# A change to a kernel

A Trainium2 kernel in raw Bass. Each change is traced through the code before it is run; then its result is given, and at the end why.

## The inputs

From the reference program:

~~~python
kernel_name = 'mk_prb_d1_jaxref_r8_fd708a'
_drawn_inputs = setup_inputs
def setup_inputs(seed: int=0):
    np.random.seed(seed)
    _w = jnp.asarray
    def _L0_attn_setup():
        import jax, jax.numpy as jnp
        import numpy as np
        N_HEADS = 16
        LOCAL_WINDOW = 64
        ROPE_BASE = 10000.0
        def _rotate_half(x):
            x1 = x[..., 0::2]
            x2 = x[..., 1::2]
            return jnp.stack((-x2, x1), axis=-1).reshape(x.shape)
        def _rope_cache(T, hd, dtype):
            half = hd // 2
            inv_freq = 1.0 / ROPE_BASE ** (jnp.arange(half, dtype=dtype) / half)
            t = jnp.arange(T, dtype=dtype)
            freqs = t[:, None] * inv_freq[None, :]
            cos = jnp.repeat(jnp.cos(freqs), 2, axis=-1)
            sin = jnp.repeat(jnp.sin(freqs), 2, axis=-1)
            return (cos, sin)
        key = jax.random.key(seed)
        k1, k2, k3, k4 = jax.random.split(key, 4)
        B, T, C = (2, 256, 128)
        x = jax.random.normal(k1, (B, T, C), dtype=jnp.float32)
        Wqkv = jax.random.normal(k2, (3 * C, C), dtype=jnp.float32) * 0.02
        Wproj = jax.random.normal(k3, (C, C), dtype=jnp.float32) * 0.02
        bproj = jax.random.normal(k4, (C,), dtype=jnp.float32) * 0.02
        return {'x': x, 'Wqkv': Wqkv, 'Wproj': Wproj, 'bproj': bproj}
    _L0_attn_in = _L0_attn_setup()
    def _L0_ffn_setup():
        import jax, jax.numpy as jnp
        import numpy as np
        NUM_EXPERTS = 8
        TOP_K = 2
        D = 128
        H = 4 * D
        B, S = (4, 256)
        key = jax.random.key(seed)
        ks = jax.random.split(key, 8)
        s = 0.02
        return {'x': jax.random.normal(ks[0], (B, S, D), dtype=jnp.float32), 'gate_w': jax.random.normal(ks[1], (NUM_EXPERTS, D), dtype=jnp.float32) * s, 'gate_b': jnp.zeros((NUM_EXPERTS,), dtype=jnp.float32), 'w1': jax.random.normal(ks[2], (NUM_EXPERTS, D, H), dtype=jnp.float32) * s, 'b1': jnp.zeros((NUM_EXPERTS, H), dtype=jnp.float32), 'w2': jax.random.normal(ks[3], (NUM_EXPERTS, H, D), dtype=jnp.float32) * s, 'b2': jnp.zeros((NUM_EXPERTS, D), dtype=jnp.float32)}
    _L0_ffn_in = _L0_ffn_setup()
    _d = {'L0_attn_x': _L0_attn_in['x'], 'L0_attn_Wqkv': _L0_attn_in['Wqkv'], 'L0_attn_Wproj': _L0_attn_in['Wproj'], 'L0_attn_bproj': _L0_attn_in['bproj'], 'L0_ffn_gate_w': _L0_ffn_in['gate_w'], 'L0_ffn_gate_b': _L0_ffn_in['gate_b'], 'L0_ffn_w1': _L0_ffn_in['w1'], 'L0_ffn_b1': _L0_ffn_in['b1'], 'L0_ffn_w2': _L0_ffn_in['w2'], 'L0_ffn_b2': _L0_ffn_in['b2']}
    _x0 = _d['L0_attn_x']
    _d['L0_attn_x'] = jax.random.normal(jax.random.fold_in(jax.random.key(seed), 1), (32, 256, 128), dtype=_x0.dtype)
    del _x0
    return _d
def setup_inputs(seed=0):
    import zlib
    import numpy as np
    out = dict(_drawn_inputs(seed))
    spreads = {'L0_ffn_gate_b': (0.0, 0.1), 'L0_ffn_b1': (0.0, 0.48), 'L0_ffn_b2': (0.0, 0.1)}
    factors = {'L0_attn_Wqkv': 6.39, 'L0_attn_Wproj': 6.27, 'L0_attn_bproj': 2.773}
    for name, (base, spread) in spreads.items():
        noise = np.random.default_rng([zlib.crc32(name.encode()), seed]).standard_normal(out[name].shape)
        drawn = base * np.exp(spread * noise) if base else spread * noise
        out[name] = jnp.asarray(drawn.astype(out[name].dtype))
    for name, factor in factors.items():
        out[name] = (out[name] * factor).astype(out[name].dtype)
    return out
~~~

## The kernel

This version passes the check below. Parts that the changes do not touch are left out, as marked.

~~~python
import concourse.bass as bass
from concourse import mybir
from contextlib import ExitStack
NT = 64
NP = 32
NU = 4 * NP
NE = 8
SL = 256
NS = 64 + 7
CUT = 26
# ... lines 11 to 40 stand in the diff
            order.extend([("etr", 0), ("etr", 1), ("up", 0)])
            for i in range(NS):
                if i + 3 < NS:
                    order.extend([("eload", i + 3), ("wload", i + 3)])
                if i + 2 < NS:
                    order.append(("etr", i + 2))
                if i + 1 < NS:
                    order.append(("up", i + 1))
# ... lines 49 to 77 stand in the diff
        k = q - (4 * CUT + 2)
        for n in pieces(k):
            order.append(("fetch", n))
# ... lines 81 to 87 left out
def attention_moe_kernel(nc, x, wqkv, wproj, bproj, gate_w, gate_b, w1, b1, w2, b2, cf, cb, out):
# ... lines 89 to 94 left out
    P = 128
    F = 512
    NEG = -3.0e38
    EPS = 1e-5
    SCALE = 8.0 ** -0.5
# ... lines 100 to 107 stand in the diff
        def sb(name, shape, dt=f32):
            return ctx.enter_context(nc.sbuf_tensor(name, shape, dt))
        xr = sb("xr", [P, NT, P])
# ... lines 111 to 123 stand in the diff
        iota8 = cf_s[:, 1152:1160]
        starts = cf_s[:, 1160:1160 + NS]
# ... lines 126 to 136 stand in the diff
        nb = sb("nb", [P, NT])
        rs = sb("rs", [P, NT])
# ... lines 139 to 141 left out
        rr = sb("rr", [P, 2, 512])
# ... lines 143 to 153 stand in the diff
        yT = sb("yT", [P, 256])
# ... lines 155 to 173 stand in the diff
        ix = sb("ix", [P, NT])
        pe_ = sb("pe_", [P, NT])
        pw = sb("pw", [P, 2, NT])
# ... lines 177 to 185 left out
        ps = ctx.enter_context(nc.psum_tensor("ps", [P, 8, 512], f32))
# ... lines 187 to 192 stand in the diff
        d_r = [semaphore(f"d_r{i}") for i in range(NQ)]
        d_m = [semaphore(f"d_m{i}") for i in range(2)]
        d_v = [semaphore(f"d_v{i}") for i in range(2)]
        d_e = [semaphore(f"d_e{i}") for i in range(4)]
        d_ew = [semaphore(f"d_ew{i}") for i in range(NW)]
# ... lines 198 to 205 stand in the diff
            "init", "bnstats", "stat", "norm", "xn", "gate", "route", "slots"))
        v_rb, v_rc, v_rr, v_mx, v_ms, v_rd, v_ys, v_att = (semaphore("v_" + n) for n in (
# ... lines 208 to 215 stand in the diff
        block = ctx.enter_context(nc.Block())
        LOADS_C = 3 * 16
# ... lines 218 to 232 stand in the diff
            return ap.unsqueeze(1).broadcast_to((P, NT, NE))
        def b8(ap):
            return ap.unsqueeze(2).broadcast_to((P, NT, NE))
        def qk_rows(i, g, n, s, hh, c0, w):
# ... lines 237 to 246 stand in the diff
                    e.wait_ge(p_lo, b + 1)
# ... lines 248 to 278 left out
                elif what == "wload":
                    i = a[0]
# ... lines 281 to 286 stand in the diff
                    e.dma_start(w1b[:, s, :], w1[bass.ds(v, 1), :, :].rearrange("a p f -> p (a f)")).then_inc(
# ... lines 288 to 298 stand in the diff
                    e.dma_start(b2b[:, s, :], b2[bass.ds(v, 1), :].broadcast_to((P, P))).then_inc(d_ew[s], 16)
# ... lines 300 to 308 left out
                elif what == "store":
# ... lines 310 to 312 left out
                    e.dma_start(ov_[:, 2 * b:2 * b + 2, :], xr[:, 2 * b:2 * b + 2, :]).then_inc(d_o, 16)
            e.wait_ge(d_o, 16 * NP)
        @block.tensor
        def _(e):
# ... lines 317 to 357 stand in the diff
                        k = e.matmul(ps[:, 5, t * 256:(t + 1) * 256], xnT[:, c0:c0 + P], wq_s[:, 0:256], start=True,
                                     stop=True, skip_group_check=True)
                    k.then_inc(e_qk, 1)
                    b5 = [(v_rb, b + 1)]
                elif what == "turn_qk":
                    b = a[0]
                    e.wait_ge(v_rc, b + 1)
                    for sem, v in b6:
                        e.wait_ge(sem, v)
                    for t in range(2):
                        for i in range(2):
                            k = e.transpose(ps[:, 6, i * 256 + t * P:i * 256 + (t + 1) * P],
# ... lines 370 to 386 stand in the diff
                    e.wait_ge(p_cb, 1)
# ... lines 388 to 406 left out
                elif what == "turn_m":
# ... lines 408 to 412 left out
                    b5 = [(a_mt, b + 1)]
                elif what == "scoresT":
                    b, t, c = a[0] // 4, a[0] // 2 % 2, a[0] % 2
                    s = b % NQ
                    e.wait_ge(d_m[b % 2], 32 * (b // 2 + 1))
# ... lines 418 to 425 stand in the diff
                    for blk in range(2) if t == 0 else (None,):
# ... lines 427 to 437 left out
                    for h4 in range(4):
                        hh = 2 * h4 + c
                        for q0, w0, m in ((0, 0, P),) if t == 0 else ((128, 64, 64), (192, 128, 64)):
                            for g in range(2):
                                k = e.matmul(ps[:, 2 + g, h4 * P + q0 % P:h4 * P + q0 % P + m],
                                             qk_rows(1, g, 51, s, hh, w0, P), qk_rows(0, g, 51, s, hh, q0, m),
                                             start=False, stop=True, skip_group_check=True)
                    k.then_inc(e_st, 1)
                elif what == "pv":
# ... lines 447 to 454 stand in the diff
                        for q0, w, n in ((0, 0, P),) if t == 0 else ((0, 1, 64), (64, 2, 64)):
                            for j in range(4):
                                o0 = t * 256 + g * P + q0
                                i0 = (4 * g + j) * P + q0
                                k = e.matmul(ps[32 * j:32 * j + 32, 4, o0:o0 + n],
                                             V[:, b % NV, w, 4 * g + j, 16 * c:16 * c + 32],
                                             PT[:, a[0] % 2, i0:i0 + n], start=t + c + g == 0, stop=c == 1,
                                             skip_group_check=True)
                    k.then_inc(e_pv, 1)
                    if a[0] % 4 == 3:
                        b4 = [(a_os, b + 1)]
                elif what == "turn_o":
# ... lines 467 to 473 left out
                    b7 = [(v_ys, b + 1)]
                elif what == "turn_y":
# ... lines 476 to 480 left out
                    b7 = [(a_yt, b + 1)]
                elif what == "proj":
# ... lines 483 to 489 left out
                    b7 = [(v_att, b + 1)]
                elif what == "etr":
# ... lines 492 to 495 left out
                    for j in range(2):
                        k = e.transpose(ps[:, 7, j * P:(j + 1) * P], xs[:, i % 4, j, 0:P], identf)
                    k.then_inc(e_xs, 1)
                    b7 = [(v_xs, i + 1)]
# ... lines 500 to 506 stand in the diff
                        e.wait_ge(*((v_mx, SC0) if s == 0 else (a_exp, ST0)))
# ... lines 508 to 514 stand in the diff
                elif what == "down":
# ... lines 516 to 521 left out
                    for j in range(2):
                        for c in range(4):
                            k = e.matmul(ps[:, bk, j * P:(j + 1) * P], hb[:, s, c, j * P:(j + 1) * P],
                                         w2b[:, i % NW, c * P:(c + 1) * P], start=c == 0, stop=c == 3,
                                         skip_group_check=True)
                    k.then_inc(e_dn, 1)
                    if s:
                        b5 = [(v_y, 3 * i + 1)]
                    else:
                        b4 = [(v_y, 3 * i + 1)]
        @block.vector
# ... lines 533 to 538 stand in the diff
                    e.wait_ge(d_x[g], 16)
                    for u in range(GR[g], GR[g + 1] + 1):
# ... lines 541 to 547 left out
                elif what == "norm":
                    g = a[0]
                    u0, u1 = GR[g], GR[g + 1]
                    y, a_, b_ = nw[:, 0, u0:u1], nw[:, 1, u0:u1], rs[:, u0:u1]
# ... lines 552 to 554 left out
                    e.wait_ge(v_nrm, nrm)
                    e.tensor_scalar(y.bitcast(i32), a_.bitcast(i32), 1, None, ALU.logical_shift_right).then_inc(v_nrm, 1)
                    nrm += 1
                    e.wait_ge(v_nrm, nrm)
# ... lines 559 to 565 stand in the diff
                        e.tensor_tensor(y, b_, b_, ALU.mult).then_inc(v_nrm, 1)
                        e.wait_ge(v_nrm, nrm + 1)
                        e.tensor_tensor(y, y, a_, ALU.mult).then_inc(v_nrm, 1)
                        e.wait_ge(v_nrm, nrm + 2)
                        e.tensor_scalar(y, y, -0.5, 1.5, ALU.mult, ALU.add).then_inc(v_nrm, 1)
                        e.wait_ge(v_nrm, nrm + 3)
                        e.tensor_tensor(b_, b_, y, ALU.mult).then_inc(v_nrm, 1)
                        nrm += 4
                    e.wait_ge(v_nrm, nrm)
# ... lines 575 to 592 stand in the diff
                        e.reduce_max(m1[:], v3(G), AX.X).then_inc(v_rt, 1)
                        e.wait_ge(v_rt, 2)
                        e.tensor_tensor(v3(t1), v3(G), b8(m1[:]), ALU.is_equal).then_inc(v_rt, 1)
# ... lines 596 to 615 left out
                    elif part == 3:
# ... lines 617 to 621 left out
                        e.wait_ge(v_rt, 12)
# ... lines 623 to 629 stand in the diff
                        e.reciprocal(pw[:, 0, :], m1[:]).then_inc(v_rt, 1)
                        e.wait_ge(v_rt, 16)
                        e.tensor_tensor(pw[:, 1, :], pe_[:], pw[:, 0, :], ALU.mult).then_inc(v_rt, 1)
# ... lines 633 to 647 stand in the diff
                        e.tensor_copy(c8[:, 1, :].bitcast(i32), c8[:, 0, :]).then_inc(v_rt, 1)
# ... lines 649 to 652 left out
                        e.tensor_scalar(c8[:, 3, :], c8[:, 2, :].bitcast(i32), float(SL), None, ALU.mult).then_inc(v_rt, 1)
# ... lines 654 to 660 stand in the diff
                        e.wait_ge(v_rt, 25)
                        k = e.tensor_tensor(t1[:], t1[:], tot[:], ALU.subtract)
# ... lines 663 to 782 left out
                elif what == "combine":
# ... lines 784 to 787 left out
                    e.tensor_tensor(xr[:, 2 * b:2 * b + 2, :], xr[:, 2 * b:2 * b + 2, :], gy[:, a[0] % NF, :, 0, :],
                                    ALU.add).then_inc(v_cmb, 1)
# ... lines 790 to 800 stand in the diff
            for n in range(NQ):
                for g in range(2):
                    e.dma_start(QK[64 * g + 48:64 * g + 51, n, 1, :].rearrange("p (r c) -> p r c", c=P),
                                onesb[0:3, :].unsqueeze(1).broadcast_to((3, 16, P))).then_inc(d_one, 16)
# ... lines 805 to 819 stand in the diff
                elif what == "hi":
                    b = a[0]
                    e.wait_ge(e_qt, b + 1)
                    if b >= 2:
                        e.wait_ge(d_w[(b - 2) % 3], 96 * ((b - 2) // 3 + 1))
                    e.activation(sp[:, b % 2, :, 0, :], ps[:, 6, :].rearrange("p (a t) -> p a t", a=2),
                                 ACT.Copy).then_inc(a_hi, 1)
                elif what == "mid":
                    b = a[0]
# ... lines 829 to 843 stand in the diff
                    e.wait_ge(e_mt, b + 1)
                    if b >= 2:
                        e.wait_ge(d_v[s2], 16 * (b // 2))
                    e.activation(mT[:, s2, :], ps[0:96, 5, 0:64].bitcast(bf16), ACT.Copy).then_inc(a_mt, 1)
# ... lines 848 to 880 left out
                elif what == "up":
# ... lines 882 to 885 left out
                    for c in range(4):
                        e.wait_ge(e_up, 2 * i + c // 2 + 1)
                        e.activation(hb[:, s, c, :], ps[:, 2 * s + c // 2, (c % 2) * SL:(c % 2 + 1) * SL], ACT.Gelu,
                                     bias=b1b[:, i % NW, c:c + 1]).then_inc(a_gel, 1)
        @block.gpsimd
# ... lines 891 to 909 stand in the diff
                        e.tensor_tensor(y, y, a_, ALU.mult).then_inc(p_nrm, 1)
                        e.wait_ge(p_nrm, k + 2)
                        e.tensor_scalar(y, y, -0.5, 1.5, ALU.mult, ALU.add).then_inc(p_nrm, 1)
# ... lines 913 to 915 left out
                        e.wait_ge(p_nrm, k)
                    e.tensor_tensor(n1, n2, b_, ALU.mult).then_inc(p_nrm, 1)
                    e.wait_ge(p_nrm, k + 1)
# ... lines 919 to 926 stand in the diff
                    b = a[0]
                    e.wait_ge(v_rr, b + 1)
                    e.wait_ge(a_mid, b + 1)
                    e.tensor_tensor(sp[:, b % 2, :, 2, :], rr[:, b % 2, :].rearrange("p (a t) -> p a t", a=2),
                                    sp[:, b % 2, :, 1, :], ALU.subtract).then_inc(p_lo, 1)
                elif what == "scatter":
                    u, n, unit_ = a
                    if u == 0:
# ... lines 935 to 943 stand in the diff
                                         in_=xn[:, u, :], in_offset=None).then_inc(d_sc[n], 16)
# ... lines 945 to 960 left out
def _constants():
# ... lines 962 to 969 left out
    S = np.repeat(sin[:, d // 2] * sign, 16, axis=1)
    C = np.concatenate([C, C], 1).reshape(2, 128, 256).transpose(1, 0, 2).reshape(128, 512)
    S = np.concatenate([S, S], 1).reshape(2, 128, 256).transpose(1, 0, 2).reshape(128, 512)
# ... lines 973 to 979 left out
    row, col = r[:, None] % 64, r[None, :] % 64
    behind = np.where(col < row, bad, 0.0)
    ahead = np.where(col > row, bad, 0.0)
    own = r[None, :] < 64
# ... lines 984 to 990 stand in the diff
# ... lines 991 to 997 left out
    cf, cb = _constants()
# ... lines 999 to 1010 left out
~~~

## The check

Each version is built for the chip and then run in the instruction-level simulator with its race detector on. The run must end, and the outputs must be finite and agree with the reference within bounds. A version can fail by a data race, a semaphore race, a deadlock, NaN or inf, wrong values, a read of memory that it has not written, or a refusal by the build. The simulator fills memory that was never written with NaN and refuses most reads of bytes that still belong to an earlier tile.

## Change 1, to the kernel above

~~~diff
--- before.py
+++ after.py
@@ -11,30 +11,57 @@
 NW = 4
 NV = 2
 NQ = 4
-GR = (0, 4, 8, 16, 24, 32, 40, 48, 56, 64)
+GR = (0,) + tuple(range(4, NT + 1, 6))
+BT = (0, 2) + tuple(range(4, NT + 1, 3))
 NG = len(GR) - 1
+NB = len(BT) - 1
 W = 132
 ROW0 = 2 + NS * SL
 NZ = 22
 NF = 16
 AHEAD = 10
 FIRST = -22
+ROUTE = 18
 def schedule():
-    order = [("stats", 0), ("norm", 0), ("turn", 0), ("stats", 1), ("norm", 1), ("turn", 1)]
-    first = ((), (("turn_o", -5),), (), (("proj", -7),))
-    middle = ((("add", 20), ("vevac", 0), ("mput", 4), ("out", -4), ("residual", -8)),
-              (("hi", 19), ("norm_y", -5), ("mget", 3)), (("rest", 18), ("msplit", 6), ("yT", -6)),
-              (("rope", 21), ("mid", 17)))
-    late = ((("turn_qk", 20), ("lo", 16)), (("turn_y", -5), ("write", 15)), (("qk", 22),),
-            (("load", 13), ("turn_m", 5), ("values", 1)))
+    order = [("stats", 0), ("norm", 0), ("turn", 0), ("xt", 0), ("turn", 1), ("xt", 1), ("vg", 0), ("vput", 0), ("vstore", 0),
+             ("stats", 1), ("norm", 1), ("vg", 1), ("vput", 1), ("vstore", 1), ("apply", 1)]
+    middle = ((("add", 20), ("mput", 4), ("out", -4), ("residual", -8)), (("hi", 19), ("mget", 3)),
+              (("rest", 18), ("norm_y", -6)), (("rope", 21), ("yT", -7), ("mid", 17)))
+    late = ((("turn_qk", 20), ("lo", 16)), (("turn_o", -5), ("msplit", 7), ("write", 15), ("vload", 3)),
+            (("qk", 22), ("turn_y", -6)), (("load", 13), ("proj", -7), ("turn_m", 5)))
+    def norm_middle(q):
+        i, k = divmod(q - FIRST, 4)
+        for n, what in ((2 * i + 2, ("", "xt", "vput", "")[k]), (2 * i + 3, ("", "", "", "xt")[k]),
+                        (2 * i + 1, ("vput", "", "", "")[k])):
+            if what and 2 <= n < NB:
+                order.append((what, n))
+        if q == ROUTE + 5 or q == ROUTE + 6:
+            order.append(("route", q - ROUTE - 1))
+    def norm_late(q):
+        i, k = divmod(q - FIRST, 4)
+        for n, what in ((2 * i + 2, ("turn", "vg", "vstore", "")[k]), (2 * i + 3, ("", "", "turn", "vg")[k]),
+                        (2 * i + 1, ("vstore", "", "", "")[k])):
+            if what and 2 <= n < NB:
+                order.append((what, n))
+        if k == 1 and i + 2 < NG:
+            order.extend([("stats", i + 2), ("norm", i + 2)])
+        if k == 2 and i + 2 < NG:
+            order.append(("apply", i + 2))
+        if (q - FIRST) % 2 == 0 and 4 + (q - FIRST) // 2 < NG:
+            order.append(("xload", 4 + (q - FIRST) // 2))
+        if q - FIRST in (4, 5, 6):
+            order.append(("bias", q - FIRST - 4))
+        if q == ROUTE + 4 or q == ROUTE + 5:
+            order.append(("count", q - ROUTE - 4))
+        if ROUTE <= q < ROUTE + 4 or ROUTE + 7 <= q < ROUTE + 10:
+            order.append(("route", q - ROUTE - (q > ROUTE + 3)))
     def put(stages, q):
         order.extend((what, (q + d) // 4) for what, d in stages[q % 4] if 0 <= (q + d) // 4 < NP)
     def pieces(k):
         return [k] if 0 <= k < 10 else [n for n in (2 * k - 10, 2 * k - 9) if n < NP] if k >= 10 else []
     moved = 0
-    routed = 2 * (NG - 2) + 1 + 8 + FIRST
+    routed = ROUTE + 10
     for q in range(FIRST, NU + 12):
-        j = q - FIRST
         if q == 4 * CUT + 1:
             for i in range(3):
                 order.extend([("eload", i), ("wload", i)])
@@ -49,29 +76,16 @@
                 order.append(("down", i))
         if 0 <= q < NU:
             order.append(("scoresT", q))
-        put(first, q)
         if 0 <= q - 1 < NU:
             order.append(("pv", q - 1))
+        norm_middle(q)
         put(middle, q)
         if 0 <= q + AHEAD < NU:
             order.append(("scores", q + AHEAD))
         put(late, q)
-        g = j // 2 + 2
-        if g < NG and j % 2 == 0:
-            order.extend([("stats", g), ("norm", g)])
-        if g < NG and j % 2 == 1:
-            order.append(("apply", g))
-        if j % 2 == 0 and 0 <= g - 1 < NG:
-            if g - 1 >= 2:
-                order.append(("turn", g - 1))
-                order.append(("gates", g - 1))
-            else:
-                order.extend([("gates", 0), ("gates", 1)])
-        if 3 <= j < 3 + NZ:
-            order.append(("clear", j - 3))
-        r = q - routed + 8
-        if 0 <= r < 8:
-            order.append(("route", r))
+        norm_late(q)
+        if 0 <= q - FIRST - 6 < NZ:
+            order.append(("clear", q - FIRST - 6))
         while moved < 2 * NT and moved * (4 * CUT - routed) < 2 * NT * (q - routed):
             order.append(("scatter", moved // 2, moved % 2, q + AHEAD))
             moved += 1
@@ -100,8 +114,10 @@
     ORDER = schedule()
     SC0, ST0 = 4 * CUT + 1 + AHEAD, 4 * CUT + 1
     Dst = [nc.dram_tensor(f"stack_{i}", (2, 6, P, 256), bf16).ap() for i in range(3)]
+    Vd = nc.dram_tensor("values", (NT * P, 384), f32).ap()
     Md = nc.dram_tensor("maxima", (2, 3 * 32, P), bf16).ap()
     Xs = nc.dram_tensor("slots_x", (NS * SL, W), f32).ap()
+    b1t = nc.dram_tensor("bias_1", (NE, P, 4), f32).ap()
     Ys = nc.dram_tensor("chosen_y", (ROW0 + 2 * NT * 128, P), f32).ap()
     ctx = ExitStack()
     with ctx:
@@ -111,13 +127,14 @@
         xflat = sb("xn", [P, NT * W])
         xn = xflat[:].rearrange("p (t c) -> p t c", c=W)
         xnT = sb("xnT", [P, NT * P])
-        wq_s = sb("wq_s", [P, 384])
+        wq_s = sb("wq_s", [P, 256])
+        wv_s = sb("wv_s", [P, NE, 17])
         wp_s = sb("wp_s", [P, P])
         gw_s = sb("gw_s", [P, NE])
         bp_s = sb("bp_s", [P, P])
         gb_s = sb("gb_s", [P, NE])
         cf_s = sb("cf_s", [P, 128 + 1024 + 8 + NS + NT + 2 * NS])
-        cb_s = sb("cb_s", [P, 7 * 128], bf16)
+        cb_s = sb("cb_s", [P, 6 * 128], bf16)
         identf = cf_s[:, 0:128]
         cosT = cf_s[:, 128:640]
         sinT = cf_s[:, 640:1152]
@@ -126,11 +143,11 @@
         first_row = cf_s[:, 1160 + NS:1160 + NS + NT]
         spare = cf_s[:, 1160 + NS + NT:].rearrange("p (i a) -> p i a", a=2)
         identb = cb_s[:, 0:128]
-        unit = cb_s[:, 256:384]
-        win = cb_s[:, 384:512]
-        win0 = cb_s[:, 512:640]
-        upper = cb_s[:, 640:768]
-        onesb = cb_s[:, 768:896]
+        unit = cb_s[:, 128:256]
+        win = cb_s[:, 256:384]
+        win0 = cb_s[:, 384:512]
+        upper = cb_s[:, 512:640]
+        onesb = cb_s[:, 640:768]
         bst = sb("bst", [P, 4, 6])
         mv = sb("mv", [P, NT, 2])
         nw = sb("nw", [P, 2, NT])
@@ -143,11 +160,13 @@
         sp = sb("sp", [P, 2, 2, 3, 256], bf16)
         QK = sb("QK", [P, NQ, 2, 8 * 256], bf16)
         V = sb("V", [P, NV, 3, 8, 48])
+        Vt = sb("Vt", [P, 2, 3, 8, 48])
         mx = sb("mx", [P, 2, 32])
         mr = sb("mr", [P, 2, 32])
         ms = sb("ms", [P, 2, 96], bf16)
         mT = sb("mT", [96, 2, P], bf16)
         PT = sb("PT", [P, 2, 1024])
+        b1r = PT[0:NE, 1, 0:512]
         Os = sb("Os", [P, 512])
         rd = sb("rd", [P, 32])
         ys = sb("ys", [P, 256])
@@ -155,19 +174,20 @@
         wv_ = xflat[:, 0:1024 * NW].rearrange("p (n a c) -> p n a c", n=NW, a=2)
         w1b, w2b = wv_[:, :, 0, :], wv_[:, :, 1, :]
         b1b = sb("b1b", [P, NW, 4])
+        b1s = sb("b1s", [P, NE, 4])
         b2b = xflat[:, 4096:4608].rearrange("p (n c) -> p n c", n=NW)
-        tmp = sb("tmp", [P, 4, F])
         xs = xflat[:, 4608:4608 + 8 * W].rearrange("p (n a c) -> p n a c", n=4, a=2)
         xsT = xflat[:, 5664:6432].rearrange("p (n c) -> p n c", n=3)
         hb = sb("hb", [P, 2, 4, SL])
         yb = xflat[:, 6432:7456].rearrange("p (n a c) -> p n a c", n=4, a=2)
         gy = xflat[:, 0:NF * 512].rearrange("p (n t a c) -> p n t a c", n=NF, t=2, a=2)
         G = sb("G", [P, NT * NE])
-        t1, t2, tot, inc_ = (tmp[:, i, :] for i in range(4))
+        t1, t2, tot, inc_ = (Vt[:].rearrange("p a t n s -> p (a t n s)")[:, F * i:F * (i + 1)] for i in range(4))
         zer = hb[:, 0, :, :].rearrange("p a b -> p (a b)")
         oh1 = hb[:, 1, 0:2, :].rearrange("p a b -> p (a b)")
         oh2 = hb[:, 1, 2:4, :].rearrange("p a b -> p (a b)")
-        cb_f = hb[:, 1, :, :].rearrange("p a b -> p (a b)")[:, 0:896]
+        wv_f = PT[:, 1, 512:640]
+        cb_f = hb[:, 1, :, :].rearrange("p a b -> p (a b)")[:, 0:768]
         Mb = sb("Mb", [P, NT * NE], bf16)
         m1 = sb("m1", [P, NT])
         m2 = sb("m2", [P, NT])
@@ -187,6 +207,9 @@
         def semaphore(name):
             return ctx.enter_context(nc.semaphore(name))
         d_i, d_q, d_c, d_k, d_z = (semaphore(n) for n in ("d_i", "d_q", "d_c", "d_k", "d_z"))
+        d_vs = [semaphore(f"d_vs{i}") for i in range(2)]
+        d_vl = [semaphore(f"d_vl{i}") for i in range(NV)]
+        d_b, d_bt, e_bt, a_bt, v_wv = (semaphore(n) for n in ("d_b", "d_bt", "e_bias", "a_bias", "v_wv"))
         d_x = [semaphore(f"d_x{g}") for g in range(NG)]
         d_sc = [semaphore(f"d_sc{i}") for i in range(2)]
         d_w = [semaphore(f"d_w{i}") for i in range(3)]
@@ -198,8 +221,8 @@
         d_ey = [semaphore(f"d_ey{i}") for i in range(4)]
         d_g = [semaphore(f"d_g{i}") for i in range(NF)]
         d_o, d_one = semaphore("d_o"), semaphore("d_one")
-        e_xt, e_gate, e_rt, e_qk, e_v, e_qt, e_sc, e_mt, e_st = (semaphore("e_" + n) for n in (
-            "xt", "gate", "route", "qk", "values", "qkT", "scores", "maxT", "scoresT"))
+        e_xt, e_vg, e_rt, e_qk, e_qt, e_sc, e_mt, e_st = (semaphore("e_" + n) for n in (
+            "xt", "values", "route", "qk", "qkT", "scores", "maxT", "scoresT"))
         e_pv, e_ot, e_yt, e_pr, e_xs, e_up, e_dn = (semaphore("e_" + n) for n in (
             "pv", "outT", "yT", "proj", "slotT", "up", "down"))
         v_init, v_bst, v_stat, v_nrm, v_xn, v_gate, v_rt, v_rs = (semaphore("v_" + n) for n in (
@@ -208,8 +231,8 @@
             "rope_b", "rope", "rest", "max", "msplit", "recip", "y", "attention"))
         v_xs, v_to, v_wt, v_y, v_row, v_cmb = (semaphore("v_" + n) for n in (
             "slotT", "slot_row", "slot_weight", "expert", "row", "combine"))
-        a_xn, a_xt, a_px, a_v, a_hi, a_mid, a_mt = (semaphore("a_" + n) for n in (
-            "xn", "xnT", "gate_exp", "v", "hi", "mid", "maxT"))
+        a_xn, a_xt, a_px, a_vp, a_hi, a_mid, a_mt = (semaphore("a_" + n) for n in (
+            "xn", "xnT", "gate_exp", "values", "hi", "mid", "maxT"))
         a_exp, a_os, a_yt, a_gel = (semaphore("a_" + n) for n in ("exp", "out", "yT", "gelu"))
         p_init, p_cb, p_nrm, p_xn, p_lo, p_b, p_cmb = (semaphore("p_" + n) for n in (
             "init", "const", "norm", "xn", "lo", "bias", "combine"))
@@ -218,15 +241,21 @@
         LOADS_K = 3 * 16
         ROUTED_POS, ROUTED_TE = 26, 34
         PNRM = 14
+        ON_POOL, ON_ACT = (0, 3, 4), (1, 2, 5)
         xv = x.rearrange("(t p) c -> p t c", p=P)
         zv = Xs.rearrange("(p j) c -> p (j c)", p=P).rearrange("p (n f) -> n p f", n=NZ)
         ZF = NS * SL // P * W // NZ
         yv = Ys[ROW0:, :].rearrange("(t p a) c -> p t a c", p=P, a=2)
         ov_ = out.rearrange("(t p) c -> p t c", p=P)
         def xn_ready(u):
-            if u < 8:
+            if u < 4:
                 return v_xn, u + 1
-            return (p_xn, 4 * (u // 8 - 1) + u % 8 + 1) if u % 8 < 4 else (a_xn, 4 * (u // 8 - 1) + u % 8 - 3)
+            g, j = divmod(u - 4, 6)
+            return (p_xn, 3 * g + ON_POOL.index(j) + 1) if j in ON_POOL else (a_xn, 3 * g + ON_ACT.index(j) + 1)
+        def bank(n):
+            return (7, 4)[n] if n < 2 else 6 - n % 2
+        def batch(u):
+            return u // 2 if u < 4 else (u - 4) // 3 + 2
         def v3(t):
             return t[:].rearrange("p (t e) -> p t e", e=NE)
         def b64(ap):
@@ -237,10 +266,33 @@
             return QK[64 * g:64 * g + n, s, i, hh * 256 + c0:hh * 256 + c0 + w]
         @block.sync
         def _(e):
-            for g in range(NG):
+            for g in range(4):
                 e.dma_start(xr[:, GR[g]:GR[g + 1], :], xv[:, GR[g]:GR[g + 1], :]).then_inc(d_x[g], 16)
             for what, *a in ORDER:
-                if what == "write":
+                if what == "xload":
+                    g = a[0]
+                    e.dma_start(xr[:, GR[g]:GR[g + 1], :], xv[:, GR[g]:GR[g + 1], :]).then_inc(d_x[g], 16)
+                elif what == "vstore":
+                    n = a[0]
+                    u0, m = BT[n], BT[n + 1] - BT[n]
+                    e.wait_ge(a_vp, n + 1)
+                    e.dma_start(Vd.rearrange("(t p) c -> p t c", p=P)[:, u0:u0 + m, :],
+                                Vt[:, n % 2, 0:m, :, :].rearrange("p t n s -> p t (n s)")).then_inc(d_vs[n % 2], 16)
+                elif what == "vload":
+                    b = a[0]
+                    for n in range(NB):
+                        if BT[n] <= 2 * b < BT[n + 1] or BT[n] <= 2 * b + 1 < BT[n + 1]:
+                            e.wait_ge(d_vs[n % 2], 16 * (n // 2 + 1))
+                    if b >= NV:
+                        e.wait_ge(e_pv, 4 * (b - NV) + 4)
+                    for w in range(3):
+                        r0 = 256 * b + 64 * w
+                        e.dma_start(V[:, b % NV, w, :, :].rearrange("p n s -> p (n s)"),
+                                    Vd[r0:r0 + P, :]).then_inc(d_vl[b % NV], 16)
+                elif what == "bias" and a[0] == 2:
+                    e.wait_ge(a_bt, 1)
+                    e.dma_start(b1t.rearrange("e p c -> p e c"), b1s[:]).then_inc(d_bt, 16)
+                elif what == "write":
                     b = a[0]
                     s = b % 2
                     Dv = Dst[b % 3].rearrange("a s c t -> a c s t")
@@ -281,6 +333,7 @@
                     s = i % NW
                     if i == 0:
                         e.wait_ge(v_rt, ROUTED_TE)
+                        e.wait_ge(d_bt, 16)
                     if i >= NW:
                         e.wait_ge(e_up, 2 * (i - NW) + 2)
                     v = e.value_load(tei[0:1, i:i + 1], min_val=0, max_val=NE - 1)
@@ -288,11 +341,11 @@
                         d_ew[s], 16)
                     if i >= NW:
                         e.wait_ge(e_dn, i - NW + 1)
-                    e.dma_start(w2b[:, s, :], w2[bass.ds(v, 1), :, :].rearrange(
-                        "a (p c) d -> p (a c d)", c=4)).then_inc(d_ew[s], 16)
+                    e.dma_start(w2b[:, s, :].rearrange("p (c d) -> p c d", c=4), w2[bass.ds(v, 1), :, :].rearrange(
+                        "a (c p) d -> p (a c) d", c=4)).then_inc(d_ew[s], 16)
                     if i >= NW:
                         e.wait_ge(a_gel, 4 * (i - NW) + 4)
-                    e.dma_start(b1b[:, s, :], b1[bass.ds(v, 1), :].rearrange("a (p c) -> p (a c)", c=4)).then_inc(
+                    e.dma_start(b1b[:, s, :], b1t[bass.ds(v, 1), :, :].rearrange("a p c -> p (a c)")).then_inc(
                         d_ew[s], 16)
                     if i >= NW:
                         e.wait_ge(v_y, 3 * (i - NW) + 1)
@@ -317,41 +370,57 @@
             b4, b5, b6, b7 = [], [], [], []
             for what, *a in ORDER:
                 if what == "turn":
-                    for u0 in range(GR[a[0]], GR[a[0] + 1], 4):
-                        q = u0 // 4
-                        B = 4 if q % 2 else 7
-                        e.wait_ge(d_i, 16)
-                        for sem, v in (b4 if B == 4 else b7):
-                            e.wait_ge(sem, v)
-                        for j in range(4):
-                            e.wait_ge(*xn_ready(u0 + j))
-                            k = e.transpose(ps[:, B, j * P:(j + 1) * P], xn[:, u0 + j, 0:P], identf)
-                        k.then_inc(e_xt, 1)
-                        if B == 4:
-                            b4 = [(a_xt, q + 1)]
-                        else:
-                            b7 = [(a_xt, q + 1)]
-                elif what == "gates":
-                    g = a[0]
-                    u0, u1 = GR[g], GR[g + 1]
-                    e.wait_ge(d_c, LOADS_C)
-                    if g:
-                        e.wait_ge(v_gate, g)
-                    e.wait_ge(a_xt, u1 // 4)
-                    for u in range(u0, u1):
-                        k = e.matmul(ps[:, 3, (u - u0) * NE:(u - u0 + 1) * NE], xnT[:, u * P:(u + 1) * P], gw_s[:],
-                                     start=True, stop=True, skip_group_check=True)
-                    k.then_inc(e_gate, 1)
-                elif what == "route" and a[0] == 4:
+                    n = a[0]
+                    B = bank(n)
+                    e.wait_ge(d_i, 16)
+                    for sem, v in {4: b4, 5: b5, 6: b6, 7: b7}[B]:
+                        e.wait_ge(sem, v)
+                    for u in range(BT[n], BT[n + 1]):
+                        e.wait_ge(*xn_ready(u))
+                        j = u - BT[n]
+                        k = e.transpose(ps[:, B, j * P:(j + 1) * P], xn[:, u, 0:P], identf)
+                    k.then_inc(e_xt, 1)
+                elif what == "vg":
+                    n = a[0]
+                    B = bank(n)
+                    e.wait_ge(v_wv, 2)
+                    e.wait_ge(a_xt, n + 1)
+                    for u in range(BT[n], BT[n + 1]):
+                        j = u - BT[n]
+                        k = e.matmul(ps[:, B, j * 136:(j + 1) * 136], xnT[:, u * P:(u + 1) * P],
+                                     wv_s[:].rearrange("p n c -> p (n c)"), start=True, stop=True, skip_group_check=True)
+                    k.then_inc(e_vg, 1)
+                    emptied = [(a_vp, n + 1), (v_gate, n + 1)]
+                    if B == 4:
+                        b4 = emptied
+                    elif B == 5:
+                        b5 = emptied
+                    elif B == 6:
+                        b6 = emptied
+                    else:
+                        b7 = emptied
+                elif what == "bias" and a[0] == 0:
+                    e.wait_ge(d_i, 16)
+                    e.wait_ge(d_b, 16)
+                    for sem, v in b4:
+                        e.wait_ge(sem, v)
+                    for c in range(4):
+                        k = e.transpose(ps[:, 4, c * NE:(c + 1) * NE], b1r[:, c * P:(c + 1) * P], identf[0:NE, 0:NE])
+                    k.then_inc(e_bt, 1)
+                    b4 = [(a_bt, 1)]
+                elif what == "count":
                     e.wait_ge(p_cb, 1)
                     e.wait_ge(v_rt, 13)
-                    e.matmul(ps[:, 2, :], upper, Mb[:], start=True, stop=True, skip_group_check=True).then_inc(e_rt, 1)
-                    e.matmul(ps[:, 3, :], onesb, Mb[:], start=True, stop=True, skip_group_check=True).then_inc(e_rt, 1)
+                    for sem, v in b6:
+                        e.wait_ge(sem, v)
+                    e.matmul(ps[:, 6, :], onesb if a[0] else upper, Mb[:], start=True, stop=True,
+                             skip_group_check=True).then_inc(e_rt, 1)
+                    b6 = [(v_rt, 18 if a[0] else 14)]
                 elif what == "qk":
                     b = a[0]
                     for sem, v in b5:
                         e.wait_ge(sem, v)
-                    e.wait_ge(a_xt, b // 2 + 1)
+                    e.wait_ge(a_xt, batch(2 * b + 1) + 1)
                     e.wait_ge(d_q, 16)
                     for t in range(2):
                         c0 = (2 * b + t) * P
@@ -370,17 +439,6 @@
                                             rc[:, t * 256 + i * P:t * 256 + (i + 1) * P], identf)
                     k.then_inc(e_qt, 1)
                     b6 = [(v_rr, b + 1)]
-                elif what == "values":
-                    b = a[0]
-                    c0 = 2 * b * P
-                    for sem, v in b6:
-                        e.wait_ge(sem, v)
-                    e.wait_ge(a_xt, b // 2 + 1)
-                    for w in range(3):
-                        k = e.matmul(ps[:, 6, w * P:(w + 1) * P], xnT[:, c0 + 64 * w:c0 + 64 * w + P], wq_s[:, 256:384],
-                                     start=True, stop=True, skip_group_check=True)
-                    k.then_inc(e_v, 1)
-                    b6 = [(a_v, b + 1)]
                 elif what == "scores":
                     b, t, c = a[0] // 4, a[0] // 2 % 2, a[0] % 2
                     s = b % NQ
@@ -418,8 +476,6 @@
                     if a[0]:
                         e.wait_ge(a_exp, a[0])
                     else:
-                        e.wait_ge(v_gate, NG)
-                        e.wait_ge(v_rt, 18)
                         e.wait_ge(d_one, 32 * NQ)
                     if a[0] == ST0:
                         e.wait_ge(a_gel, 4 * NS)
@@ -447,8 +503,7 @@
                     b, t, c = a[0] // 4, a[0] // 2 % 2, a[0] % 2
                     e.wait_ge(a_exp, a[0] + 1)
                     if a[0] % 4 == 0:
-                        e.wait_ge(p_init, 2)
-                        e.wait_ge(a_v, b + 1)
+                        e.wait_ge(d_vl[b % NV], 48 * (b // NV + 1))
                         for sem, v in b4:
                             e.wait_ge(sem, v)
                     for g in range(2):
@@ -500,7 +555,6 @@
                 elif what == "up":
                     i = a[0]
                     s = i % 2
-                    wv = w1b[:, i % NW, :].rearrange("p (f c) -> p f c", c=4)
                     e.wait_ge(d_ew[i % NW], 64 * (i // NW + 1))
                     e.wait_ge(v_xs, i + 1)
                     if i < 2:
@@ -508,7 +562,7 @@
                     for c in range(4):
                         if i >= 2 and c % 2 == 0:
                             e.wait_ge(a_gel, 4 * (i - 2) + c + 2)
-                        k = e.matmul(ps[:, 2 * s + c // 2, (c % 2) * SL:(c % 2 + 1) * SL], wv[:, :, c],
+                        k = e.matmul(ps[:, 2 * s + c // 2, (c % 2) * SL:(c % 2 + 1) * SL], w1b[:, i % NW, c * P:(c + 1) * P],
                                      xsT[:, i % 3, :], start=True, stop=True, skip_group_check=True)
                         if c % 2:
                             k.then_inc(e_up, 1)
@@ -533,6 +587,10 @@
         def _(e):
             nrm = 0
             e.memset(zer[:], 0.0).then_inc(v_init, 1)
+            e.wait_ge(d_q, 32)
+            e.tensor_copy(wv_s[:, :, 0:16], wv_f.rearrange("p (n c) -> p n c", c=16)).then_inc(v_wv, 1)
+            e.wait_ge(d_c, LOADS_C)
+            e.tensor_copy(wv_s[:, :, 16], gw_s[:]).then_inc(v_wv, 1)
             for what, *a in ORDER:
                 if what == "stats":
                     g = a[0]
@@ -559,7 +617,7 @@
                     e.tensor_scalar(b_.bitcast(i32), y.bitcast(i32), -1.0, float(0x5f3759df), ALU.mult,
                                     ALU.add).then_inc(v_nrm, 1)
                     nrm += 1
-                    if g >= 2:
+                    if g:
                         continue
                     for _ in range(3):
                         e.wait_ge(v_nrm, nrm)
@@ -575,18 +633,20 @@
                     for u in range(u0, u1):
                         e.tensor_scalar(xn[:, u, 0:P], xr[:, u, :], mv[:, u, 0:1], rs[:, u:u + 1], ALU.subtract,
                                         ALU.mult).then_inc(v_xn, 1)
-                elif what == "gates":
-                    g = a[0]
-                    u0, u1 = GR[g], GR[g + 1]
-                    e.wait_ge(e_gate, g + 1)
-                    e.wait_ge(d_c, LOADS_C)
+                elif what == "vput":
+                    n = a[0]
+                    u0, u1 = BT[n], BT[n + 1]
+                    e.wait_ge(e_vg, n + 1)
                     e.tensor_tensor(G[:, u0 * NE:u1 * NE].rearrange("p (t e) -> p t e", e=NE),
-                                    ps[:, 3, 0:(u1 - u0) * NE].rearrange("p (t e) -> p t e", e=NE),
-                                    gb_s[:].unsqueeze(1).broadcast_to((P, u1 - u0, NE)), ALU.add).then_inc(v_gate, 1)
+                                    ps[:, bank(n), 0:(u1 - u0) * 136].rearrange("p (t e c) -> p t e c", c=17, e=NE)[
+                                        :, :, :, 16], gb_s[:].unsqueeze(1).broadcast_to((P, u1 - u0, NE)),
+                                    ALU.add).then_inc(v_gate, 1)
                 elif what == "route":
                     part = a[0]
                     if part == 0:
-                        e.wait_ge(v_gate, NG)
+                        e.wait_ge(v_gate, NB)
+                        for i in range(2):
+                            e.wait_ge(d_vs[i], 16 * (NB // 2))
                         e.wait_ge(p_cb, 1)
                         e.tensor_copy(xn[:, :, P], first_row).then_inc(v_row, 1)
                         e.tensor_scalar(c8[:, 5, :], iota8, -8.0, None, ALU.add).then_inc(v_rt, 1)
@@ -623,7 +683,7 @@
                         e.tensor_tensor(Mb[:], oh1[:], oh2[:], ALU.add).then_inc(v_rt, 1)
                     elif part == 4:
                         e.wait_ge(e_rt, 1)
-                        e.tensor_copy(t1[:], ps[:, 2, :]).then_inc(v_rt, 1)
+                        e.tensor_copy(t1[:], ps[:, 6, :]).then_inc(v_rt, 1)
                         e.wait_ge(a_px, 1)
                         e.tensor_scalar(m1[:], pe_[:], 1.0, None, ALU.add).then_inc(v_rt, 1)
                         e.wait_ge(v_rt, 15)
@@ -633,15 +693,16 @@
                         e.wait_ge(v_rt, 17)
                         e.tensor_copy(xn[:, :, P + 3], pw[:, 1, :]).then_inc(v_row, 1)
                         e.tensor_tensor(xn[:, :, P + 2], pw[:, 0, :], pw[:, 1, :], ALU.subtract).then_inc(v_row, 1)
+                    elif part == 5:
                         e.wait_ge(e_rt, 2)
-                        e.tensor_copy(tot[:], ps[:, 3, :]).then_inc(v_rt, 1)
+                        e.tensor_copy(tot[:], ps[:, 6, :]).then_inc(v_rt, 1)
                         e.wait_ge(v_rt, 18)
                         e.wait_ge(p_init, 3)
                         for ex in range(NE):
                             k = e.tensor_tensor_scan(v3(inc_)[:, :, ex], ones8[:], v3(tot)[:, :, ex], 0.0, ALU.mult,
                                                      ALU.add)
                         k.then_inc(v_rt, 1)
-                    elif part == 5:
+                    elif part == 6:
                         e.wait_ge(v_rt, 19)
                         e.tensor_scalar(c8[:, 0, :], v3(inc_)[:, NT - 1, :], float(SL - 1), None, ALU.add).then_inc(v_rt, 1)
                         e.wait_ge(v_rt, 20)
@@ -654,7 +715,7 @@
                         e.wait_ge(v_rt, 23)
                         e.tensor_tensor_scan(c8[:, 4, :], ones8[:, 0:NE], c8[:, 3, :], 0.0, ALU.mult,
                                              ALU.add).then_inc(v_rt, 1)
-                    elif part == 6:
+                    elif part == 7:
                         e.wait_ge(v_rt, 24)
                         e.tensor_tensor(c8[:, 0, :], c8[:, 4, :], c8[:, 3, :], ALU.subtract)
                         e.tensor_tensor(t1[:], inc_[:], t1[:], ALU.add).then_inc(v_rt, 1)
@@ -790,11 +851,13 @@
         @block.scalar
         def _(e):
             e.dma_start(cf_s[:, 0:128], cf[:, 0:128]).then_inc(d_i, 16)
-            e.dma_start(wq_s[:], wqkv).then_inc(d_q, 16)
+            e.dma_start(wq_s[:], wqkv[:, 0:256]).then_inc(d_q, 16)
+            e.dma_start(wv_f, wqkv[:, 256:384]).then_inc(d_q, 16)
             for o, i in ((gw_s[:], gate_w), (gb_s[:], gate_b.partition_broadcast(P)), (cf_s[:, 128:], cf[:, 128:])):
                 e.dma_start(o, i).then_inc(d_c, 16)
             for o, i in ((cb_f, cb), (wp_s[:], wproj), (bp_s[:], bproj.partition_broadcast(P))):
                 e.dma_start(o, i).then_inc(d_k, 16)
+            e.dma_start(b1r, b1).then_inc(d_b, 16)
             e.wait_ge(v_init, 1)
             e.activation(PT[:, 0, 0:8], zer[:, 0:8], ACT.Exp)
             e.wait_ge(p_cb, 1)
@@ -805,15 +868,31 @@
             for what, *a in ORDER:
                 if what == "apply":
                     g = a[0]
-                    e.wait_ge(p_nrm, PNRM * (g - 1))
-                    for u in range(GR[g] + 4, GR[g + 1]):
+                    e.wait_ge(p_nrm, PNRM * g)
+                    for j in ON_ACT:
+                        u = GR[g] + j
                         e.activation(xn[:, u, 0:P], xr[:, u, :], ACT.Identity, bias=nb[:, u:u + 1],
                                      scale=rs[:, u:u + 1]).then_inc(a_xn, 1)
-                elif what == "turn":
-                    for u0 in range(GR[a[0]], GR[a[0] + 1], 4):
-                        q = u0 // 4
-                        e.wait_ge(e_xt, q + 1)
-                        e.activation(xnT[:, u0 * P:(u0 + 4) * P], ps[:, 4 if q % 2 else 7, :], ACT.Copy).then_inc(a_xt, 1)
+                elif what == "xt":
+                    n = a[0]
+                    e.wait_ge(e_xt, n + 1)
+                    e.activation(xnT[:, BT[n] * P:BT[n + 1] * P], ps[:, bank(n), 0:(BT[n + 1] - BT[n]) * P],
+                                 ACT.Copy).then_inc(a_xt, 1)
+                elif what == "vput":
+                    n = a[0]
+                    m = BT[n + 1] - BT[n]
+                    e.wait_ge(e_vg, n + 1)
+                    e.wait_ge(p_init, 2)
+                    if n >= 2:
+                        e.wait_ge(d_vs[n % 2], 16 * (n // 2))
+                    vo = Vt[:, n % 2, 0:m, :, :].rearrange("p t n (a s) -> p (t n) a s", s=16)
+                    vi = ps[:, bank(n), 0:m * 136].rearrange("p (n c) -> p n c", c=17)[:, :, 0:16]
+                    e.activation(vo[:, :, 0:3:2, 0:8], vi.rearrange("p n (a s) -> p n a s", s=8),
+                                 ACT.Copy).then_inc(a_vp, 1)
+                elif what == "bias" and a[0] == 1:
+                    e.wait_ge(e_bt, 1)
+                    e.activation(b1s[:].rearrange("p e c -> p c e"), ps[:, 4, 0:32].rearrange("p (c e) -> p c e", e=NE),
+                                 ACT.Copy).then_inc(a_bt, 1)
                 elif what == "route" and a[0] == 3:
                     e.wait_ge(v_rt, 12)
                     e.activation(pe_[:], pe_[:], ACT.Exp).then_inc(a_px, 1)
@@ -829,15 +908,6 @@
                     e.wait_ge(v_rr, b + 1)
                     e.activation(sp[:, b % 2, :, 1, :], rr[:, b % 2, :].rearrange("p (a t) -> p a t", a=2),
                                  ACT.Copy).then_inc(a_mid, 1)
-                elif what == "vevac":
-                    b = a[0]
-                    e.wait_ge(e_v, b + 1)
-                    e.wait_ge(p_init, 2)
-                    if b >= NV:
-                        e.wait_ge(e_pv, 4 * (b - NV) + 4)
-                    vo = V[:, b % NV, :, :, :].rearrange("p w n (a s) -> p (w n) a s", s=16)
-                    e.activation(vo[:, :, 0:3:2, 0:8], ps[:, 6, 0:384].rearrange("p (n a s) -> p n a s", a=2, s=8),
-                                 ACT.Copy).then_inc(a_v, 1)
                 elif what == "mput":
                     b = a[0]
                     s2 = b % 2
@@ -891,19 +961,19 @@
         def _(e):
             e.wait_ge(d_k, LOADS_K)
             e.tensor_copy(cb_s[:], cb_f).then_inc(p_cb, 1)
-            e.memset(V[:].rearrange("p a w n s -> p (a w n s)"), 0.0).then_inc(p_init, 1)
+            e.memset(Vt[:].rearrange("p a w n s -> p (a w n s)"), 0.0).then_inc(p_init, 1)
             e.wait_ge(p_init, 1)
-            e.memset(V[:].rearrange("p a w n (c s) -> p (a w n) c s", s=16)[:, :, 0:3:2, 8:9], 1.0).then_inc(p_init, 1)
+            e.memset(Vt[:].rearrange("p a w n (c s) -> p (a w n) c s", s=16)[:, :, 0:3:2, 8:9], 1.0).then_inc(p_init, 1)
             e.wait_ge(p_init, 2)
             e.memset(ones8[:], 1.0).then_inc(p_init, 1)
             for what, *a in ORDER:
-                if what == "norm" and a[0] >= 2:
+                if what == "norm" and a[0] >= 1:
                     g = a[0]
                     u0, u1 = GR[g], GR[g + 1]
                     y, a_, b_ = nw[:, 0, u0:u1], nw[:, 1, u0:u1], rs[:, u0:u1]
                     n1, n2 = nb[:, u0:u1], mv[:, u0:u1, 0]
-                    k = PNRM * (g - 2)
-                    e.wait_ge(v_nrm, 15 * 2 + 3 * (g - 1))
+                    k = PNRM * (g - 1)
+                    e.wait_ge(v_nrm, 15 + 3 * g)
                     for _ in range(3):
                         e.tensor_tensor(y, b_, b_, ALU.mult).then_inc(p_nrm, 1)
                         e.wait_ge(p_nrm, k + 1)
@@ -919,8 +989,9 @@
                     e.tensor_scalar(n1, n1, -1.0, 0.0, ALU.mult, ALU.add).then_inc(p_nrm, 1)
                 elif what == "apply":
                     g = a[0]
-                    e.wait_ge(p_nrm, PNRM * (g - 1))
-                    for u in range(GR[g], GR[g] + 4):
+                    e.wait_ge(p_nrm, PNRM * g)
+                    for j in ON_POOL:
+                        u = GR[g] + j
                         e.tensor_scalar(xn[:, u, 0:P], xr[:, u, :], mv[:, u, 0:1], rs[:, u:u + 1], ALU.subtract,
                                         ALU.mult).then_inc(p_xn, 1)
                 elif what == "lo":
@@ -935,9 +1006,9 @@
                         e.wait_ge(v_rt, ROUTED_POS)
                         e.wait_ge(v_row, 4)
                         e.wait_ge(d_z, 16 * NZ)
-                        e.wait_ge(v_xn, 8)
-                        e.wait_ge(a_xn, 4 * (NG - 2))
-                        e.wait_ge(p_xn, 4 * (NG - 2))
+                        e.wait_ge(v_xn, 4)
+                        e.wait_ge(a_xn, (NT - 4) // 2)
+                        e.wait_ge(p_xn, (NT - 4) // 2)
                     if n == 0 or u % 2:
                         e.wait_ge(v_mx, min(unit_, NU))
                     e.indirect_dma_start(out=Xs, out_offset=bass.IndirectOffsetOnAxis(ap=pos[:, n, u:u + 1], axis=0),
@@ -984,7 +1055,7 @@
     win = np.where(own, behind, ahead)
     win0 = np.where(own, ahead, bad)
     up = (r[:, None] < r[None, :]).astype(np.float32)
-    cb = np.concatenate([np.eye(128), -np.eye(128), row == col, win, win0, up, np.ones((128, 128))], 1).astype(np.float32)
+    cb = np.concatenate([np.eye(128), row == col, win, win0, up, np.ones((128, 128))], 1).astype(np.float32)
     return np.ascontiguousarray(cf.astype(np.float32)), np.ascontiguousarray(cb)
 def kernel(**inputs):
     import numpy as _np
~~~

### Trace

1. Hunks in order.
- GR, BT: new groups and batches, counts NG and NB.
- schedule: value/gate work becomes turn, xt, vg, vput, vstore, vload; bias, count and xload are added; route is respaced.
- DRAM: Vd and b1t.
- SBUF: wq_s narrowed; wv_s, Vt, b1s added; tmp removed, with t1..inc_ aliasing Vt; cb_s loses 128 columns; b1r and wv_f lie in PT[:, 1].
- Semaphores: d_vs, d_vl, d_b, d_bt, e_bt, a_bt, v_wv, e_vg, a_vp.
- sync: xload, vstore, vload, bias 2, new w2 and b1 layouts.
- tensor: banks from `bank(n)`, count in bank 6, values removed, scoresT and pv waits altered.
- vector, scalar, gpsimd: vput, route parts 4 to 8, normalization and apply by groups of 6, Vt memsets.

2. Counts. GR is 0,4,10,...,64, so NG=11. BT is 0,2,4,7,...,64, so NB=22. `batch(3)=1`, `batch(4)=2`, `batch(63)=21`, all matching BT. Each later group has three tiles on Pool and three on Activation: u=4 gives p_xn 1 and u=5 gives a_xn 1. The totals `(NT - 4) // 2` = 30 equal 10 groups of 3.

3. Normalization. Group 0 adds 3+12=15 to v_nrm and each later group 3, so group g ends at 15+3g, which is the Pool wait. Pool adds 14 per group from `PNRM * (g - 1)`, and apply waits 14g. Group 2 has stats at q=-21 and apply at -20; turn 4 comes at -18. The last batch, 21, has turn 16, vg 17, vput 18 and vstore 18. Route 0 follows at late 18.

4. Startup. Vector waits for d_q 32 and d_c 48; those DMAs are issued by scalar before any blocking wait. vg waits `v_wv, 2`. The order stats 0, norm 0, turn 0, xt 0, turn 1, xt 1, vg 0, vput 0 closes no cycle. gb_s is ready because Vector already waited for all of d_c.

5. Can qk's `e.wait_ge(d_q, 16)` be met by the wrong one of two loads? Two unordered DMAs now add 16 each. PE has already passed `v_wv, 2` in vg 0, though, and Vector passed `e.wait_ge(d_q, 32)` before that. Both increments therefore precede qk's wait. The wait decides nothing, and wq_s has landed.

6. Values. vg writes 136 columns per tile, at most 408 of 512. Column 17n+c for c<16 is value column 16n+c; column 17e+16 is gate e. Scalar writes a=0 and a=2, s 0:8 of Vt. The memsets put zero elsewhere and one at offset 8, and `p_init, 2` precedes. vstore writes 384 floats per token; vload w reads rows 256b+64w to +127, ending at 256b+255 for w=2. That gives V the same window layout as the removed vevac.

7. Slots. Vt slot n%2: vput n waits `d_vs[n % 2], 16 * (n // 2)`, so store n-2 has finished and each d_vs has one store in flight. vload waits for every covering batch (b=0: n=0; b=2: n=2; b=31: n=20 and 21). V slot b%2 waits e_pv 4(b-2)+4, and pv waits 48 per use. A wait on the full increments is what the Trainium skill's DMA page requires for a dependent DMA, and it is present.

8. Bank 6. Even turn at late q%4=2, vg at late 3, vput at middle 0, then turn_qk at late 0. turn sets no bank list; is there an intruder before vg? Between them PE has scores, scoresT, pv and the bias transposes, in banks 0 to 4, proj, in bank 7, and turn_m, in bank 5.

9. Bank 5. Odd turn at late 0, vg at late 1, vput at middle 2, qk at late 2, rope at middle 3, turn_m at late 3, mput at middle 0. vg waits `a_xt` for its batch; every other successor on PE waits through b5. Bank 4 holds turn 1, then the bias transposes at q=-18, which wait b4; pv at q=1 waits a_bt. Bank 7 goes from batch 0 to turn_o at q=5. The scoresT waits that were removed guarded the gate and count banks 2 and 3, which are no longer so used.

10. Count and route. count 0 is at late 22 and part 4 at middle 23; count 1 at late 23 waits v_rt 14, exactly the t1 copy; part 5 at middle 24 makes 18; turn_qk at late 24 waits 18. Parts 6, 7, 8 fall at 25 to 27. The final part's branch header is left out, so its new number cannot be checked. Vt holds 2304 floats, enough for four times 512, and part 0 waits both d_vs at 176 before reusing it.

11. vput reads one bank from two engines. After `e.wait_ge(e_vg, n + 1)`, Activation reads columns 0:16 and Vector column 16 of ps bank(n), with no wait between the two. Is it a fault? The Trainium skill's PSUM page says Activation and Vector reads of one bank × quadrant collide on the chip. No value is written by either and PE waits for both, so no data can change order in the memory model. Whether the check counts two reads as a bank conflict is not settled by the printed lines. This stays open and is a real hazard on silicon.

12. Bias and experts. b1r is 8×128 per transpose with an 8×8 identity, giving ps[:, 4, 8c+e]; b1s[p,e,c]=b1[e,128c+p]. b1t stores that, and `wait_ge(d_bt, 16)` guards the first load. up now takes columns cP to (c+1)P of w1, so hidden index 128c+p; w2's `(c p)` and b1b agree. wv_f and b1r in PT[:, 1] are consumed before unit 1's exp: PE waits v_wv, and Activation waits e_bt.

13. Rescheduled attention. turn_o 4b+5, norm_y and turn_y 4b+6, yT and proj 4b+7, residual 4b+8: consistent. msplit b at late 4b-7 follows scores 4b+3 issued at that q; turn_m follows at 4b-5. At q=105 banks 4, 5 and 7 have releases already issued at 104 or earlier.

14. Space. Vt +9216, tmp -8192, wq_s -512, wv_s +544, cb_s -256, b1s +128: net +928 bytes. Some allocations are left out, so no total is formed.

15. Weighing. Layouts, counts and bank releases close. The riskiest new access is the Vt alias as t1, closed by `e.wait_ge(d_vs[i], 16 * (NB // 2))`. The remaining doubt is the two-engine read in vput, which would be B, ahead of the unseen last route part, which would be D. A pass is the likelier forecast.

Verdict before the run: it passes the check (chance of passing: 64 in 100).

### Result

The version failed with a data race.

~~~text
PsumBankConflict: PSUM bank conflict (core 0): Activation READ(ps) and the earlier DVE READ(ps) both use PSUM bank 7, partitions 0-31, and nothing orders them: the earlier instruction is DVE instruction #31 and engine Activation is only synchronized with DVE instructions through #30.
Prior Instruction I-12807 : DVE TensorTensor wait:S[e_values]>=1 out=[dt.float32@G_set:[[512, 128], [1, 16]]] in=[dt.float32@ps_set+3600:[[4096, 128], [17, 16]], dt.float32@gb_s_set:[[8, 128], [0, 2], [1, 8]]] op=AluOpType.add  update:S[v_gate]++1
Current Instruction I-16024 : ACT Activation wait:S[p_init]>=2 out=[dt.float32@Vt_set:[[2304, 128], [48, 16], [32, 2], [1, 8]]] in=[dt.float32@ps_set+3584:[[4096, 128], [17, 16], [1, 16]], 0, 1, 0] func=ActivationFunctionType.Copy  update:S[a_values]++1
~~~

## Trying a fix

Step 11 found this. DVE #31 is Vector's `vput` 0 on the gate columns; the Activation copy reads the value columns of bank 7, synchronized with DVE only through #30. The repair must order every batch's two reads: `v_gate` at `n + 1` does so.

~~~diff
--- before.py
+++ after.py
@@ -884,4 +884,5 @@
                     e.wait_ge(e_vg, n + 1)
                     e.wait_ge(p_init, 2)
+                    e.wait_ge(v_gate, n + 1)
                     if n >= 2:
                         e.wait_ge(d_vs[n % 2], 16 * (n // 2))
~~~

Only Vector raises `v_gate`, once per batch, so the wait covers all 22 batches and banks 4 to 7. Vector's `vput` n waits only for `e_vg` and earlier work, so no cycle closes, and no space is used. The remaining risk is a fault hidden so far, chiefly `e.wait_ge(d_q, 16)` beside two unordered loads, though both end before it, and the unseen last route part. Chance of passing: 77 in 100.

The patched version passed the check.

The run bears out that ordering the two reads of `vput` clears the conflict, and no other fault showed; the patched version was not run on a chip. The patch cures the fault and keeps the change. It gives up any overlap between Vector's gate read and Activation's value read of one batch. Activation's `e.wait_ge(e_vg, n + 1)` is now implied by its wait for `v_gate`. The printed lines show no other place to mend.

## Why change 1 failed

The deciding rule is in the Trainium skill's PSUM page: two engines on one bank × quadrant collide, reads against reads and disjoint columns included. The check applies the same rule.

Before the change the two results lay apart. The gates were in `ps[:, 3]` and read by Vector, the values in `ps[:, 6]` and read by Activation.

A chip can be harmed too: that page reports `PSUM_COLLISION`, status 1004, and wrong data for colliding reads.

The trace in hindsight. Step 11 found the exact pair but left the finding open. It argued that "No value is written by either", so no data can change order in the memory model. That treats the case as a read/write race only. The PSUM page it cited also says that colliding readers mostly get wrong data. The step did call the pair a real hazard on silicon, but the forecast still leaned to a pass.

It also called the check's view unsettled, which was true of the printed lines: the kinds of failure listed do not name a PSUM bank conflict. The first run settles it, since the check reports the conflict of two reads as a data race.

Step 15 then ranked the `t1` alias as the riskiest access. The bank reviews of steps 8 and 9 followed when a bank passes to its next user, not two engines emptying it at once. Step 7 has one false example, without effect on the result: for b=31 the tiles 62 and 63 both lie in batch 21, and it is b=30 that needs batches 20 and 21. Other recounted figures hold: NB = 22, 176 on each `d_vs`, and the net 928 bytes.

To carry over. When a change merges two matmul results into one PSUM bank, check that engines evacuating it are ordered against each other by bank and quadrant, even when both only read and their columns are disjoint.
